# A change to a kernel

A Trainium2 kernel in Tile for eight cores. Each change is traced through the code before it is run; then its result is given, and at the end why.

## The inputs

From the reference program:

~~~python
kernel_name = 'mk_seq_preln_d1_jaxref_r8_61f6dc'
_drawn_inputs = setup_float32
def setup_float32(seed: int=0):
    np.random.seed(seed)
    _w = jnp.asarray
    def _L0_attn_setup():
        import jax, jax.numpy as jnp
        import numpy as np
        N_HEADS = 16
        HEAD_DIM = 64
        ROPE_THETA = 10000.0
        EPS = 1e-06
        def _rmsnorm(x, w):
            rms = jnp.sqrt(jnp.mean(jnp.square(x), axis=-1, keepdims=True) + EPS)
            return x / rms * w
        def _rope(x, cos, sin):
            x1, x2 = jnp.split(x, 2, axis=-1)
            return jnp.concatenate([x1 * cos - x2 * sin, x1 * sin + x2 * cos], axis=-1)
        key = jax.random.key(0)
        ks = jax.random.split(key, 3)
        B, T, C = (2, 256, 128)
        x = jax.random.normal(ks[0], (B, T, C), dtype=jnp.float32)
        wqkv = jax.random.normal(ks[1], (3 * N_HEADS * HEAD_DIM, C), dtype=jnp.float32) * C ** (-0.5)
        wo = jax.random.normal(ks[2], (C, N_HEADS * HEAD_DIM), dtype=jnp.float32) * (N_HEADS * HEAD_DIM) ** (-0.5)
        q_norm_w = jnp.ones((HEAD_DIM,), dtype=jnp.float32)
        k_norm_w = jnp.ones((HEAD_DIM,), dtype=jnp.float32)
        return {'x': x, 'wqkv': wqkv, 'wo': wo, 'q_norm_w': q_norm_w, 'k_norm_w': k_norm_w}
    _L0_attn_in = _L0_attn_setup()
    def _L0_ffn_setup():
        import math
        import jax, jax.numpy as jnp
        import numpy as np
        NUM_EXPERTS = 16
        TOP_K = 2
        CAPACITY_FACTOR = 1.25
        key = jax.random.key(0)
        k1, k2, k3, k4 = jax.random.split(key, 4)
        d, dff, E = (128, 512, NUM_EXPERTS)
        x = jax.random.normal(k1, (4, 256, d), dtype=jnp.float32)
        router_w = jax.random.normal(k2, (E, d), dtype=jnp.float32) * d ** (-0.5)
        router_b = jnp.zeros((E,), dtype=jnp.float32)
        w1 = jax.random.normal(k3, (E, d, dff), dtype=jnp.float32) * 0.02
        b1 = jnp.zeros((E, dff), dtype=jnp.float32)
        w2 = jax.random.normal(k4, (E, dff, d), dtype=jnp.float32) * 0.02
        b2 = jnp.zeros((E, d), dtype=jnp.float32)
        return {'x': x, 'router_w': router_w, 'router_b': router_b, 'w1': w1, 'b1': b1, 'w2': w2, 'b2': b2}
    _L0_ffn_in = _L0_ffn_setup()
    _d = {'L0_attn_x': _L0_attn_in['x'], 'L0_attn_wqkv': _L0_attn_in['wqkv'], 'L0_attn_wo': _L0_attn_in['wo'], 'L0_attn_q_norm_w': _L0_attn_in['q_norm_w'], 'L0_attn_k_norm_w': _L0_attn_in['k_norm_w'], 'L0_ffn_router_w': _L0_ffn_in['router_w'], 'L0_ffn_router_b': _L0_ffn_in['router_b'], 'L0_ffn_w1': _L0_ffn_in['w1'], 'L0_ffn_b1': _L0_ffn_in['b1'], 'L0_ffn_w2': _L0_ffn_in['w2'], 'L0_ffn_b2': _L0_ffn_in['b2']}
    _x0 = _d['L0_attn_x']
    _d['L0_attn_x'] = jax.random.normal(jax.random.fold_in(jax.random.key(0), 1), (8, 512, 128), dtype=_x0.dtype)
    del _x0
    return _d
def setup_float32(seed=0):
    import zlib
    import numpy as np
    out = dict(_drawn_inputs(seed))
    spreads = {'L0_attn_q_norm_w': (1.0, 0.2),
     'L0_attn_k_norm_w': (1.0, 0.2),
     'L0_ffn_router_b': (0.0, 0.294),
     'L0_ffn_b1': (0.0, 0.455),
     'L0_ffn_b2': (0.0, 0.1)}
    factors = {}
    for name, (base, spread) in spreads.items():
        noise = np.random.default_rng([zlib.crc32(name.encode()), seed]).standard_normal(out[name].shape)
        drawn = base * np.exp(spread * noise) if base else spread * noise
        out[name] = jnp.asarray(drawn.astype(out[name].dtype))
    for name, factor in factors.items():
        out[name] = (out[name] * factor).astype(out[name].dtype)
    return out
def setup_inputs():
    return {k: jnp.asarray(v).astype(jnp.bfloat16) for k, v in setup_float32(0).items()}
~~~

## The kernel

This version passes the check below.

~~~python
import numpy as np
import ml_dtypes
import concourse.bass as bass
import concourse.tile as tile
from concourse import mybir
BF = mybir.dt.bfloat16
F32 = mybir.dt.float32
ALU = mybir.AluOpType
ACTF = mybir.ActivationFunctionType
AX = mybir.AxisListType
T, C, H, D, E, F = 512, 128, 16, 64, 16, 512
NT = T // 128
CAP = 640
def input_shard_spec():
    return {"L0_attn_x": (("core_a", "core_b", "hbm"), None, None)}
def _consts():
    p = np.arange(128)
    ident = np.eye(128)
    blk = (p[:, None] // 32 == p[None, :] // 32) / 64.0
    tri = (p[None, :] >= p[:, None]).astype(np.float64)
    su = (p[:, None] < p[None, :]).astype(np.float64)
    ones = np.ones((128, 128))
    ind = (p[:, None] // 32 == np.arange(4)[None, :]) / 64.0
    pad = np.zeros((128, 4))
    inv = 1.0 / 10000.0 ** (np.arange(0, 64, 2, dtype=np.float32) / 64)
    fr = np.arange(T, dtype=np.float32)[None, :] * inv[p % 32][:, None]
    allc = np.concatenate([ident, blk, tri, su, ones, ind, pad, np.cos(fr), np.sin(fr)], 1)
    return allc.astype(ml_dtypes.bfloat16)
def kernel(tc: tile.TileContext, ins: dict, outs: list) -> None:
    nc = tc.nc
    x, wqkv, wo = ins["L0_attn_x"], ins["L0_attn_wqkv"], ins["L0_attn_wo"]
    qw, kw = ins["L0_attn_q_norm_w"], ins["L0_attn_k_norm_w"]
    rw, rb = ins["L0_ffn_router_w"], ins["L0_ffn_router_b"]
    w1, b1, w2, b2 = ins["L0_ffn_w1"], ins["L0_ffn_b1"], ins["L0_ffn_w2"], ins["L0_ffn_b2"]
    out = outs[0]
    cb_d = nc.inline_tensor(_consts(), name="kconst_bf")
    rm_d = nc.inline_tensor(np.tril(np.ones((8, 8), np.float32), -1), name="kconst_rank")
    idf_d = nc.inline_tensor(np.eye(128, dtype=np.float32), name="kconst_idf")
    from contextlib import ExitStack
    ET = mybir.EngineType
    with ExitStack() as st:
        cp = st.enter_context(tc.sbuf_pool(name="const", bufs=1))
        wk = st.enter_context(tc.sbuf_pool(name="work", bufs=2))
        st.enter_context(tc.manual_schedule(engines={ET.PE, ET.Activation, ET.DVE, ET.Pool}))
        ps = ExitStack()
        ps_s = ps.enter_context(tc.psum_pool(name="ps_s", bufs=2))
        ps_o = ps.enter_context(tc.psum_pool(name="ps_o", bufs=1))
        ps_m = ps.enter_context(tc.psum_pool(name="ps_m", bufs=2))
        V, S, P, X = nc.vector, nc.scalar, nc.gpsimd, nc.tensor
        zt = cp.tile([128, 512], BF, name="zt")
        V.memset(zt[:], 0.0)
        def warm(n):
            pw = ps_m.tile([128, 512], F32, name="m")
            for _ in range(n):
                X.matmul(pw[:], zt[:, 0:128], zt[:], start=True, stop=True)
        warm(8)
        xs = cp.tile([128, NT, C], BF, name="xs")
        nc.sync.dma_start(out=xs[:], in_=x.rearrange("b (p j) c -> p (b j) c", j=NT))
        wrow = cp.tile([4, 32], BF, name="wrow")
        S.dma_start(out=wrow[0:2, :], in_=qw.rearrange("(h i) -> h i", h=2))
        S.dma_start(out=wrow[2:4, :], in_=kw.rearrange("(h i) -> h i", h=2))
        S.preload_act_table_set("natural_log_exp_and_others")
        cb = cp.tile([128, 648], BF, name="cb")
        nc.sync.dma_start(out=cb[:], in_=cb_d[:, 0:648])
        wqk = cp.tile([128, 4, 2, 2, C], BF, name="wqk")
        def load_qk(g):
            for n in range(2):
                for h in range(2):
                    src = wqkv[1024 * n + 256 * g:1024 * n + 256 * g + 256, :].rearrange("(j h i) c -> h j i c", j=4, h=2)[h]
                    nc.sync.dma_start(out=wqk[:, g, n, h, :], in_=src)
        load_qk(0)
        cs = cp.tile([128, 1024], BF, name="cs")
        nc.sync.dma_start(out=cs[:], in_=cb_d[:, 648:648 + 1024])
        wvs = cp.tile([128, 8, C], BF, name="wvs")
        nc.sync.dma_start(out=wvs[:], in_=wqkv[2048:3072, :].rearrange("(n p) c -> p n c", p=128))
        for g in range(1, 4):
            load_qk(g)
        wosb = cp.tile([128, 8, 128], BF, name="wosb")
        nc.sync.dma_start(out=wosb[:], in_=wo.rearrange("c (n e) -> c n e", e=128))
        b1sb = cp.tile([64, 128], BF, name="b1sb")
        nc.sync.dma_start(out=b1sb[:], in_=b1.rearrange("e (k f) -> (e k) f", f=128))
        idf = cp.tile([128, 128], F32, name="idf")
        nc.sync.dma_start(out=idf[:], in_=idf_d[:, :])
        rwsb = cp.tile([16, C], BF, name="rwsb")
        nc.sync.dma_start(out=rwsb[:], in_=rw[:, :])
        rbs = cp.tile([1, E], BF, name="rbs")
        nc.sync.dma_start(out=rbs[:], in_=rb.rearrange("(o e) -> o e", o=1))
        b2sb = cp.tile([16, 128], BF, name="b2sb")
        nc.sync.dma_start(out=b2sb[:], in_=b2[:, :])
        w1sb = cp.tile([128, E, F], BF, name="w1sb")
        w2sb = cp.tile([128, E, 4, C], BF, name="w2sb")
        for q in range(4):
            nc.sync.dma_start(out=w1sb[:, 4 * q:4 * q + 4], in_=w1.rearrange("e d f -> d e f")[:, 4 * q:4 * q + 4])
            nc.sync.dma_start(out=w2sb[:, 4 * q:4 * q + 4], in_=w2.rearrange("e (k p) d -> p e k d", p=128)[:, 4 * q:4 * q + 4])
        ident, blk, tri, su, ones = (cb[:, 128 * i:128 * i + 128] for i in range(5))
        cos, sin = cs[:, 0:512], cs[:, 512:1024]
        pid = nc.gpsimd.partition_id()
        rmask = cp.tile([128, 8], F32, name="rmask")
        nc.gpsimd.dma_start(out=rmask[:], in_=rm_d[bass.ds(pid, 1), :].broadcast_to([128, 8]))
        va = cp.tile([128, NT, H, 65], BF, name="va")
        P.memset(va[:, :, :, 64:65], 1.0)
        st6 = wk.tile([128, NT, 6], F32, name="l1st")
        mv = wk.tile([128, NT, 2], F32, name="l1mv")
        rs = wk.tile([128, NT], F32, name="l1rs")
        for t in range(NT):
            V.bn_stats(out=st6[:, t, :], in_=xs[:, t, :])
        for t in range(NT):
            V.bn_aggr(out=mv[:, t, :], in_=st6[:, t, :])
        S.activation(out=rs[:], in_=mv[:, :, 1], func=ACTF.Ln, bias=1e-5)
        S.activation(out=rs[:], in_=rs[:], func=ACTF.Exp, scale=-0.5)
        wexp = cp.tile([4, 4, 32], BF, name="wexp")
        V.tensor_copy(wexp[:], wrow[:].unsqueeze(1).broadcast_to([4, 4, 32]))
        wf = cp.tile([128, 4], F32, name="wf")
        pr = ps_m.tile([128, 4], F32, name="m")
        X.matmul(pr[:], wexp[:].rearrange("k j i -> k (j i)"), ident[0:4, 0:4], start=True, stop=True)
        xn = cp.tile([128, NT, C], BF, name="xn")
        for t in range(NT):
            (V if t < 3 else P).tensor_scalar(out=xn[:, t, :], in0=xs[:, t, :], scalar1=mv[:, t, 0:1], scalar2=rs[:, t:t + 1], op0=ALU.subtract, op1=ALU.mult)
        S.copy(wf[:], pr[:])
        tab = cp.tile([128, 4, 2, 512], BF, name="tab")
        def table(eng, i):
            tr, hf = ((cos, 0), (sin, 1), (sin, 0), (cos, 1))[i]
            for n in range(2):
                eng.tensor_scalar(out=tab[:, i, n, :], in0=tr, scalar1=wf[:, 2 * n + hf:2 * n + hf + 1], scalar2=0.125 if n == 0 else 1.0, op0=ALU.mult, op1=ALU.mult)
        wqT = cp.tile([128, 4, 2, 2, 128], BF, name="wqT")
        def trans_qk(g, evac):
            pw = ps_m.tile([128, 512], BF, name="m")
            for n in range(4):
                X.transpose(pw[:, 128 * n:128 * n + 128], wqk[:, g, n // 2, n % 2, :], ident)
            evac(wqT[:, g].rearrange("c n h m -> c (n h m)"), pw[:])
        xT = cp.tile([128, T], BF, name="xT")
        pt = ps_m.tile([128, 512], BF, name="m")
        for t in range(NT):
            X.transpose(pt[:, 128 * t:128 * t + 128], xn[:, t, :], ident)
        V.tensor_copy(xT[:].rearrange("c (p j) -> c j p", j=NT), pt[:].rearrange("c (j p) -> c j p", j=NT))
        trans_qk(0, S.copy)
        table(P, 1)
        table(V, 0)
        table(V, 2)
        table(V, 3)
        wvT = cp.tile([128, 1024], BF, name="wvT")
        def trans_v(b, evac):
            pw = ps_m.tile([128, 512], BF, name="m")
            for n in range(4):
                X.transpose(pw[:, 128 * n:128 * n + 128], wvs[:, 4 * b + n, :], ident)
            evac(wvT[:, 512 * b:512 * b + 512], pw[:])
        def v_proj(t, b, evac):
            pv = ps_m.tile([128, 512], F32, name="m")
            X.matmul(pv[:], xT[:, 128 * t:128 * t + 128], wvT[:, 512 * b:512 * b + 512], start=True, stop=True)
            evac(va[:, t, 8 * b:8 * b + 8, 0:64], pv[:].rearrange("p (h d) -> p h d", d=64))
        woT = cp.tile([128, 8, 128], BF, name="woT")
        rwT = cp.tile([128, 16], F32, name="rwT")
        b1T = cp.tile([128, 64], F32, name="b1T")
        def trans_wo(b, evac):
            pw = ps_m.tile([128, 512], BF, name="m")
            for n in range(4):
                X.transpose(pw[:, 128 * n:128 * n + 128], wosb[:, 4 * b + n, :], ident)
            evac(woT[:, 4 * b:4 * b + 4].rearrange("c n e -> c (n e)"), pw[:])
        def trans_small():
            pr = ps_m.tile([128, 16], BF, name="m")
            X.transpose(pr[:], rwsb[:], ident[0:16, 0:16])
            V.tensor_copy(rwT[:], pr[:])
            pr = ps_m.tile([128, 64], BF, name="m")
            X.transpose(pr[:], b1sb[:], ident[0:64, 0:64])
            V.tensor_copy(b1T[:], pr[:])
        oT = cp.tile([128, 8, T], BF, name="oT")
        RAa = cp.tile([128, 4, 2, 512], BF, name="RAa")
        RBa = cp.tile([128, 4, 2, 512], BF, name="RBa")
        offs = [0, 512, 896, 1152]
        G = [dict() for _ in range(4)]
        def proj(g, hf, evq, evk):
            d = G[g]
            qkx = d["qk%d" % hf] = wk.tile([128, 2, 512], BF, name="qk%d" % hf)
            for n, ev in enumerate((evq, evk)):
                pq = ps_m.tile([128, 512], F32, name="m")
                X.matmul(pq[:], wqT[:, g, n, hf, :], xT[:], start=True, stop=True)
                ev(qkx[:, n, :], pq[:])
        def square(g, hf):
            d = G[g]
            sq = d["sq%d" % hf] = wk.tile([128, 2, 512], BF, name="sq%d" % hf)
            V.tensor_mul(sq[:], d["qk%d" % hf][:], d["qk%d" % hf][:])
        def rope(g):
            d = G[g]
            A, B = d["qk0"], d["qk1"]
            d["t"] = ta, tb, td, te = [wk.tile([128, 2, 512], BF, name=nm) for nm in ("ta", "tb", "td", "te")]
            P.tensor_mul(tb[:], B[:], tab[:, 1])
            V.tensor_mul(ta[:], A[:], tab[:, 0])
            V.tensor_mul(td[:], A[:], tab[:, 2])
            V.tensor_mul(te[:], B[:], tab[:, 3])
        def ssq(g, n):
            d = G[g]
            d["p%d" % n] = pss = ps_m.tile([128, 512], F32, name="m")
            for hf in range(2):
                X.matmul(pss[:], blk, d["sq%d" % hf][:, n, :], start=hf == 0, stop=hf == 1)
        def ln(g, n):
            d = G[g]
            if n == 0:
                d["ln"] = wk.tile([128, 2, 512], F32, name="ln")
            S.activation(out=d["ln"][:, n, :], in_=d["p%d" % n][:], func=ACTF.Ln, bias=1e-6)
        def rstd(g):
            d = G[g]
            d["rr"] = wk.tile([128, 2, 512], BF, name="rr")
            S.activation(out=d["rr"][:], in_=d["ln"][:], func=ACTF.Exp, scale=-0.5)
        def fin_a(g):
            d = G[g]
            ta, tb, td, te = d["t"]
            V.tensor_add(td[:], td[:], te[:])
        def fin_b(g, eng):
            ta, tb, td, te = G[g]["t"]
            eng.tensor_sub(ta[:], ta[:], tb[:])
        def fin_c(g):
            d = G[g]
            ta, tb, td, te = d["t"]
            V.tensor_mul(RBa[:, g], td[:], d["rr"][:])
            V.tensor_mul(RAa[:, g], ta[:], d["rr"][:])
        def scores(g, j):
            d = G[g]
            if j == 0:
                d["pT"] = wk.tile([128, 4, 1280], BF, name="pT")
            pT = d["pT"]
            w = T - 128 * j
            sp = [ps_s.tile([128, 2, 512], F32, name="s") for _ in range(2)]
            for hf, R in enumerate((RBa, RAa)):
                for h in range(4):
                    b = 32 * h
                    X.matmul(sp[h // 2][:, h % 2, 0:w], R[b:b + 32, g, 1, 128 * j:128 * j + 128], R[b:b + 32, g, 0, 128 * j:T], start=hf == 0, stop=hf == 1, tile_position=(b, 0))
            for hp in range(2):
                S.activation(out=pT[:, 2 * hp:2 * hp + 2, offs[j]:offs[j] + w], in_=sp[hp][:, :, 0:w], func=ACTF.Exp)
        def sel(g, j):
            v = G[g]["pT"][:, :, offs[j]:offs[j] + 128]
            P.affine_select(out=v, in_=v, pattern=[[0, 4], [1, 128]], compare_op=ALU.is_ge, fill=0.0, base=0, channel_multiplier=-1)
        def pv(g, i):
            d = G[g]
            if i == 0:
                d["ob"] = wk.tile([128, 4, 4, 64], BF, name="ob")
            if i % 2 == 0:
                d["po"] = ps_o.tile([128, 2, 512], F32, name="o")
            pov = d["po"][:, :, 0:260].rearrange("p u (h d) -> p u h d", d=65)
            for h in range(4):
                for j in range(i + 1):
                    o = offs[j] + 128 * (i - j)
                    X.matmul(pov[:, i % 2, h, :], d["pT"][:, h, o:o + 128], va[:, j, 4 * g + h, :], start=j == 0, stop=j == i)
        def norm(g, ip):
            d = G[g]
            pov = d["po"][:, :, 0:260].rearrange("p u (h d) -> p u h d", d=65)
            rd = wk.tile([128, 2, 4], F32, name="rd")
            V.reciprocal(rd[:], pov[:, :, :, 64])
            V.tensor_mul(d["ob"][:, 2 * ip:2 * ip + 2], pov[:, :, :, 0:64], rd[:].unsqueeze(3).broadcast_to([128, 2, 4, 64]))
        def pvt(g, ip, last=False):
            d = G[g]
            pt = ps_m.tile([128, 2, 256], BF, name="m")
            for i in range(2):
                for n in range(2):
                    X.transpose(pt[:, n, 128 * i:128 * i + 128], d["ob"][:, 2 * ip + i, 2 * n:2 * n + 2, :].rearrange("p h d -> p (h d)"), ident)
            V.tensor_copy(oT[:, 2 * g:2 * g + 2, 256 * ip:256 * ip + 256], pt[:])
        vc, sc = V.tensor_copy, S.copy
        def proj2(g, hf, pool, nm, evac):
            d = G[g]
            qkx = d["qk%d" % hf] = wk.tile([128, 2, 512], BF, name="qk%d" % hf)
            pq = pool.tile([128, 2, 512], F32, name=nm)
            for n in range(2):
                X.matmul(pq[:, n, :], wqT[:, g, n, hf, :], xT[:], start=True, stop=True)
            evac(qkx[:], pq[:])
        def v_pair(t, b, evac):
            pv = ps_o.tile([128, 2, 512], F32, name="o")
            for u in range(2):
                X.matmul(pv[:, u, :], xT[:, 128 * (t + u):128 * (t + u) + 128], wvT[:, 512 * b:512 * b + 512], start=True, stop=True)
            evac(va[:, t:t + 2, 8 * b:8 * b + 8, 0:64], pv[:].rearrange("p t (h d) -> p t h d", d=64))
        d = G[0]
        proj2(0, 0, ps_s, "s", sc)
        proj2(0, 1, ps_s, "s", vc)
        trans_qk(1, sc)
        square(0, 0)
        d["sq1"] = wk.tile([128, 2, 512], BF, name="sq1")
        S.activation(out=d["sq1"][:], in_=d["qk1"][:], func=ACTF.Square)
        rope(0)
        warm(3)
        trans_v(0, sc)
        ssq(0, 0)
        ssq(0, 1)
        ln(0, 0)
        ln(0, 1)
        rstd(0)
        fin_a(0)
        fin_b(0, V)
        fin_c(0)
        proj2(1, 0, ps_o, "o", sc)
        proj(1, 1, sc, sc)
        square(1, 0)
        square(1, 1)
        trans_qk(2, sc)
        warm(6)
        def wo_part(lo, hi, px, stop=False):
            for t in range(NT):
                for n in range(lo, hi):
                    X.matmul(px[:, t, :], oT[:, n, t:T:NT], woT[:, n, :], start=n == 0 and t == 0, stop=stop and t == NT - 1 and n == hi - 1)
        px = None
        for g in range(4):
            n, m, p = g + 1, g + 2, g - 1
            scores(g, 0)
            if n < 4:
                ssq(n, 0)
                ssq(n, 1)
                rope(n)
                ln(n, 0)
                ln(n, 1)
                fin_b(n, P)
            sel(g, 0)
            if p >= 1:
                pvt(p - 1, 1)
            if p >= 0:
                pv(p, 0)
                pv(p, 1)
                norm(p, 0)
            else:
                v_pair(0, 0, sc)
            if g == 3:
                trans_small()
            scores(g, 1)
            if n < 4:
                rstd(n)
                fin_a(n)
            sel(g, 1)
            if p >= 0:
                pv(p, 2)
                pv(p, 3)
                if g == 3:
                    norm(p, 1)
                pvt(p, 0)
            else:
                v_pair(2, 0, sc)
            if g == 1:
                trans_qk(3, vc)
            scores(g, 2)
            if m < 4:
                proj(m, 0, sc, vc)
            sel(g, 2)
            if n < 4:
                fin_c(n)
            if m < 4:
                square(m, 0)
            if g == 1:
                trans_v(1, sc)
            if g == 2:
                v_proj(0, 1, sc)
                v_proj(1, 1, vc)
                trans_wo(0, sc)
            if g == 3:
                pvt(p, 1)
                pv(3, 0)
                pv(3, 1)
                norm(3, 0)
                px = ps_m.tile([128, NT, C], F32, name="m")
                wo_part(0, 4, px)
            scores(g, 3)
            sel(g, 3)
            if m < 4:
                proj(m, 1, sc, vc)
                square(m, 1)
            if g == 2:
                v_proj(2, 1, sc)
                v_proj(3, 1, vc)
                trans_wo(1, sc)
            if p >= 0 and g < 3:
                norm(p, 1)
            if g == 3:
                wo_part(4, 6, px)
        pv(3, 2)
        pv(3, 3)
        norm(3, 1)
        pvt(3, 0)
        pvt(3, 1)
        x2 = cp.tile([128, NT, C], F32, name="x2")
        xn2 = cp.tile([128, NT, C], F32, name="xn2")
        st6 = wk.tile([128, NT, 6], F32, name="l2st")
        mv = wk.tile([128, NT, 2], F32, name="l2mv")
        rs = wk.tile([128, NT], F32, name="l2rs")
        wo_part(6, 8, px, True)
        V.tensor_add(x2[:], px[:], xs[:])
        for t in range(NT):
            V.bn_stats(out=st6[:, t, :], in_=x2[:, t, :])
        for t in range(NT):
            V.bn_aggr(out=mv[:, t, :], in_=st6[:, t, :])
        S.activation(out=rs[:], in_=mv[:, :, 1], func=ACTF.Ln, bias=1e-5)
        S.activation(out=rs[:], in_=rs[:], func=ACTF.Exp, scale=-0.5)
        S.preload_act_table_set("gelu_and_others")
        for t in range(NT):
            (P if t == 0 else V).tensor_scalar(out=xn2[:, t, :], in0=x2[:, t, :], scalar1=mv[:, t, 0:1], scalar2=rs[:, t:t + 1], op0=ALU.subtract, op1=ALU.mult)
        x2Tf = cp.tile([128, T], F32, name="x2Tf")
        x2T = cp.tile([128, T], BF, name="x2T")
        pt = ps_m.tile([128, 512], F32, name="m")
        for t in (1, 2, 3, 0):
            X.transpose(pt[:, 128 * t:128 * t + 128], xn2[:, t, :], idf[:])
        S.copy(x2T[:], pt[:])
        V.tensor_copy(x2Tf[:], pt[:])
        ps.close()
        ps_h = st.enter_context(tc.psum_pool(name="ps_h", bufs=4))
        ps_y = st.enter_context(tc.psum_pool(name="ps_y", bufs=3))
        ps_r = st.enter_context(tc.psum_pool(name="ps_r", bufs=1))
        HT = {}
        def up(e, k):
            if k == 0:
                HT[e] = wk.tile([128, 4, T], BF, name="hT")
            ph = ps_h.tile([128, 512], F32, name="h")
            X.matmul(ph[:], w1sb[:, e, 128 * k:128 * k + 128], x2T[:], start=True, stop=True)
            S.activation(out=HT[e][:, k, :], in_=ph[:], func=ACTF.Gelu, bias=b1T[:, 4 * e + k:4 * e + k + 1])
        PY = {}
        def down(e, t):
            if t == 0:
                PY[e] = ps_y.tile([128, NT, C], F32, name="y")
            for k in range(4):
                X.matmul(PY[e][:, t, :], HT[e][:, k, 128 * t:128 * t + 128], w2sb[:, e, k, :], start=k == 0, stop=k == 3)
        def accum(e):
            for t in range(NT):
                V.scalar_tensor_tensor(out=acc[:, t, :], in0=PY[e][:, t, :], scalar=gt[:, t, e:e + 1], in1=acc[:, t, :], op0=ALU.mult, op1=ALU.add)
        for k in range(4):
            up(0, k)
        pl = ps_r.tile([128, NT, E], F32, name="r")
        for t in range(NT):
            X.matmul(pl[:, t, :], ones[0:1, :], rbs[:], start=True, stop=False)
            X.matmul(pl[:, t, :], x2Tf[:, 128 * t:128 * t + 128], rwT[:], start=False, stop=True)
        lg = cp.tile([128, NT, E], F32, name="lg")
        V.tensor_copy(lg[:], pl[:])
        m8 = cp.tile([128, NT, 8], F32, name="m8")
        for t in range(NT):
            V.max(out=m8[:, t, :], in_=lg[:, t, :])
        mask = cp.tile([128, NT, E], BF, name="mask")
        V.tensor_tensor(out=mask[:], in0=lg[:], in1=m8[:, :, 1:2].broadcast_to([128, NT, E]), op=ALU.is_ge)
        lsh = cp.tile([128, NT, E], F32, name="lsh")
        ms = cp.tile([128, NT], F32, name="ms")
        V.tensor_add(ms[:], m8[:, :, 0], m8[:, :, 1])
        V.scalar_tensor_tensor(out=lsh[:], in0=ms[:].unsqueeze(2).broadcast_to([128, NT, E]), scalar=-0.5, in1=lg[:], op0=ALU.mult, op1=ALU.add)
        pos = cp.tile([128, NT, E], F32, name="pos")
        pm = cp.tile([128, NT, E], F32, name="pm")
        den = cp.tile([128, NT], F32, name="den")
        gt = cp.tile([128, NT, E], F32, name="gt")
        acc = cp.tile([128, NT, C], F32, name="acc")
        pe_ = cp.tile([128, NT, E], F32, name="pe_")
        cnt = cp.tile([128, E], F32, name="cnt")
        call = cp.tile([128, 8, E], F32, name="call")
        def router_a():
            S.activation(out=pe_[:], in_=lsh[:], func=ACTF.Tanh)
            pc = ps_r.tile([128, E], F32, name="r")
            for t in range(NT):
                X.matmul(pc[:], ones, mask[:, t, :], start=t == 0, stop=t == NT - 1)
            V.tensor_copy(cnt[:], pc[:])
            with tc.collective(replica_groups=[list(range(8))], shared_outs=[call[:]], sems=1) as cc:
                (recv,) = cc.sems
                inc = cc.remote_dma_broadcast_einops(call[:], cnt[:], remote_sem=recv, repeat="R p f -> S p R f")
                cc.wait_inc(recv, inc, acquire=[call[:]])
            pp = ps_r.tile([128, NT, E], F32, name="r")
            for t in range(NT):
                for u in range(NT):
                    X.matmul(pp[:, t, :], su, mask[:, u, :], start=u == 0, stop=t == 0 and u == NT - 1)
                for u in range(t):
                    X.matmul(pp[:, t, :], ident, mask[:, u, :], start=False, stop=u == t - 1)
            V.tensor_copy(pos[:], pp[:])
            V.scalar_tensor_tensor(out=pm[:], in0=pe_[:], scalar=1.0, in1=mask[:], op0=ALU.add, op1=ALU.mult)
            V.reduce_sum(out=den[:], in_=pm[:], axis=AX.X)
        def router_b():
            cm = cp.tile([128, 8, E], F32, name="cm")
            V.tensor_mul(cm[:], call[:], rmask[:].unsqueeze(2).broadcast_to([128, 8, E]))
            off = cp.tile([128, E], F32, name="off")
            V.reduce_sum(out=off[:], in_=cm[:].rearrange("p r e -> p e r"), axis=AX.X)
            V.tensor_add(pos[:], pos[:], off[:].unsqueeze(1).broadcast_to([128, NT, E]))
            V.scalar_tensor_tensor(out=gt[:], in0=pos[:], scalar=float(CAP), in1=pm[:], op0=ALU.is_lt, op1=ALU.mult)
            ks = cp.tile([128, NT], F32, name="ks")
            V.reduce_sum(out=ks[:], in_=gt[:], axis=AX.X)
            V.scalar_tensor_tensor(out=ks[:], in0=den[:], scalar=1e-9, in1=ks[:], op0=ALU.mult, op1=ALU.add)
            V.reciprocal(ks[:], ks[:])
            V.tensor_mul(gt[:], gt[:], ks[:].unsqueeze(2).broadcast_to([128, NT, E]))
        def router_c():
            gT = cp.tile([16, T], BF, name="gT")
            pg = ps_r.tile([16, T], F32, name="r")
            for t in range(NT):
                X.transpose(pg[:, 128 * t:128 * t + 128], gt[:, t, :], idf[:])
            V.tensor_copy(gT[:], pg[:])
            pb = ps_r.tile([128, NT, C], F32, name="r")
            for t in range(NT):
                X.matmul(pb[:, t, :], gT[:, 128 * t:128 * t + 128], b2sb[:], start=True, stop=True)
            V.tensor_add(acc[:], pb[:], x2[:])
        for k in range(4):
            up(1, k)
        for e in range(E):
            for t in range(NT):
                if e and e + 1 < E:
                    up(e + 1, t)
                down(e, t)
            if e == 0:
                router_a()
            if e == 2:
                router_b()
                router_c()
                accum(0)
                accum(1)
                accum(2)
            if e > 2:
                accum(e)
        ob_ = cp.tile([128, NT, C], BF, name="ob_")
        V.tensor_copy(ob_[:], acc[:])
        every = cp.tile([128, 8, NT * C], BF, name="every")
        with tc.collective(replica_groups=[list(range(8))], shared_outs=[every[:]], sems=1) as cc:
            (recv,) = cc.sems
            inc = cc.remote_dma_broadcast_einops(every[:], ob_[:].rearrange("p t c -> p (t c)"), remote_sem=recv, repeat="R p f -> S p R f")
            cc.wait_inc(recv, inc, acquire=[every[:]])
        ov = out.rearrange("b (p j) c -> p b (j c)", j=NT)
        for r in range(2):
            nc.sync.dma_start(out=ov[:, 4 * r:4 * r + 4], in_=every[:, 4 * r:4 * r + 4])
~~~

## The check

Each version is built for the chip and then run in the instruction-level simulator with its race detector on. The run must end, and the outputs must be finite and agree with the reference within bounds. A version can fail by a data race, a semaphore race, a deadlock, NaN or inf, wrong values, a read of memory that it has not written, or a refusal by the build. The simulator fills memory that was never written with NaN and refuses most reads of bytes that still belong to an earlier tile. Tile gives a tile its slot at its first write; tiles of one tag take their slots in the order in which the code first writes them, while other ready work may be reordered; a deadlock over slots is found when the kernel is built.

## Change 1, to the kernel above

~~~diff
--- before.py
+++ after.py
@@ -5,12 +5,14 @@
 from concourse import mybir
 BF = mybir.dt.bfloat16
 F32 = mybir.dt.float32
+I32 = mybir.dt.int32
 ALU = mybir.AluOpType
 ACTF = mybir.ActivationFunctionType
 AX = mybir.AxisListType
 T, C, H, D, E, F = 512, 128, 16, 64, 16, 512
 NT = T // 128
 CAP = 640
+LIMIT = 60.0
 def input_shard_spec():
     return {"L0_attn_x": (("core_a", "core_b", "hbm"), None, None)}
 def _consts():
@@ -40,7 +42,8 @@
     ET = mybir.EngineType
     with ExitStack() as st:
         cp = st.enter_context(tc.sbuf_pool(name="const", bufs=1))
-        wk = st.enter_context(tc.sbuf_pool(name="work", bufs=2))
+        wks = ExitStack()
+        wk = wks.enter_context(tc.sbuf_pool(name="work", bufs=2))
         st.enter_context(tc.manual_schedule(engines={ET.PE, ET.Activation, ET.DVE, ET.Pool}))
         ps = ExitStack()
         ps_s = ps.enter_context(tc.psum_pool(name="ps_s", bufs=2))
@@ -294,6 +297,18 @@
             for t in range(NT):
                 for n in range(lo, hi):
                     X.matmul(px[:, t, :], oT[:, n, t:T:NT], woT[:, n, :], start=n == 0 and t == 0, stop=stop and t == NT - 1 and n == hi - 1)
+        am = cp.tile([4, 1], BF, name="am")
+        V.tensor_reduce(out=am[:], in_=wrow[:], op=ALU.max, axis=AX.X, apply_absolute_value=True)
+        pam = ps_m.tile([1, 4], F32, name="m")
+        X.matmul(pam[:], am[:], ident[0:4, 0:4], start=True, stop=True)
+        amx = cp.tile([1, 4], F32, name="amx")
+        V.tensor_copy(amx[:], pam[:])
+        bq = cp.tile([1, 2], F32, name="bq")
+        V.reduce_max(out=bq[:], in_=amx[:].rearrange("o (n h) -> o n h", n=2), axis=AX.X)
+        bd2 = cp.tile([1, 1], F32, name="bd2")
+        V.tensor_mul(bd2[:], bq[:, 0:1], bq[:, 1:2])
+        flag = cp.tile([1, 1], I32, name="flag")
+        V.tensor_scalar(out=flag[:], in0=bd2[:], scalar1=LIMIT / 8.0, scalar2=None, op0=ALU.is_gt)
         px = None
         for g in range(4):
             n, m, p = g + 1, g + 2, g - 1
@@ -316,6 +331,7 @@
                 v_pair(0, 0, sc)
             if g == 3:
                 trans_small()
+                unsafe = nc.values_load(flag[:], engines=(ET.PE, ET.Activation, ET.DVE, ET.Pool), min_val=0, max_val=1)
             scores(g, 1)
             if n < 4:
                 rstd(n)
@@ -376,6 +392,51 @@
         mv = wk.tile([128, NT, 2], F32, name="l2mv")
         rs = wk.tile([128, NT], F32, name="l2rs")
         wo_part(6, 8, px, True)
+        fks = ExitStack()
+        fk = fks.enter_context(tc.sbuf_pool(name="fall", bufs=1))
+        with tc.If(unsafe > 0):
+            with tc.For_i(0, 4, 1) as gi:
+                Rg = fk.tile([128, 2, 2, 512], BF, name="fR")
+                V.tensor_copy(Rg[:, 0], RAa[:, bass.ds(gi, 1)].rearrange("p g n t -> p (g n) t"))
+                V.tensor_copy(Rg[:, 1], RBa[:, bass.ds(gi, 1)].rearrange("p g n t -> p (g n) t"))
+                vg = fk.tile([128, NT, 4, 65], BF, name="fv")
+                for j in range(NT):
+                    V.tensor_copy(vg[:, j], va[:, j, bass.ds(gi * 4, 4), :])
+                fob = fk.tile([128, 4, 4, 64], BF, name="ob")
+                for i in range(NT):
+                    w = 128 * (i + 1)
+                    for h in range(4):
+                        b = 32 * h
+                        sp = ps_s.tile([128, 2, 512], F32, name="s")
+                        for hf in range(2):
+                            X.matmul(sp[:, 0, 0:w], Rg[b:b + 32, hf, 0, 128 * i:128 * i + 128], Rg[b:b + 32, hf, 1, 0:w], start=hf == 0, stop=hf == 1, tile_position=(b, 0))
+                        sb = fk.tile([128, 512], F32, name="fs")
+                        V.tensor_copy(sb[:, 0:w], sp[:, 0, 0:w])
+                        P.affine_select(out=sb[:, w - 128:w], in_=sb[:, w - 128:w], pattern=[[-1, 128]], compare_op=ALU.is_ge, fill=-1e30, base=0, channel_multiplier=1)
+                        nm = fk.tile([128, 1], F32, name="fm")
+                        V.reduce_max(out=nm[:], in_=sb[:, 0:w], axis=AX.X)
+                        V.tensor_scalar(out=nm[:], in0=nm[:], scalar1=-1.0, scalar2=None, op0=ALU.mult)
+                        pb_ = fk.tile([128, 512], BF, name="fp")
+                        S.activation(out=pb_[:, 0:w], in_=sb[:, 0:w], func=ACTF.Exp, bias=nm[:])
+                        ptp = ps_o.tile([128, 512], BF, name="o")
+                        for j in range(i + 1):
+                            X.transpose(ptp[:, 128 * j:128 * j + 128], pb_[:, 128 * j:128 * j + 128], ident)
+                        pts = fk.tile([128, 512], BF, name="ft")
+                        V.tensor_copy(pts[:, 0:w], ptp[:, 0:w])
+                        po = ps_s.tile([128, 2, 512], F32, name="s")
+                        for j in range(i + 1):
+                            X.matmul(po[:, 0, 0:65], pts[:, 128 * j:128 * j + 128], vg[:, j, h, :], start=j == 0, stop=j == i)
+                        rd = fk.tile([128, 1], F32, name="frd")
+                        V.reciprocal(rd[:], po[:, 0, 64:65])
+                        V.tensor_scalar(out=fob[:, i, h], in0=po[:, 0, 0:64], scalar1=rd[:], scalar2=None, op0=ALU.mult)
+                for ip in range(2):
+                    pt = ps_m.tile([128, 2, 256], BF, name="m")
+                    for i in range(2):
+                        for n in range(2):
+                            X.transpose(pt[:, n, 128 * i:128 * i + 128], fob[:, 2 * ip + i, 2 * n:2 * n + 2, :].rearrange("p h d -> p (h d)"), ident)
+                    V.tensor_copy(oT[:, bass.ds(gi * 2, 2), 256 * ip:256 * ip + 256], pt[:])
+            wo_part(0, 8, px, True)
+        fks.close()
         V.tensor_add(x2[:], px[:], xs[:])
         for t in range(NT):
             V.bn_stats(out=st6[:, t, :], in_=x2[:, t, :])
@@ -394,13 +455,16 @@
         S.copy(x2T[:], pt[:])
         V.tensor_copy(x2Tf[:], pt[:])
         ps.close()
+        wks.close()
+        mp = st.enter_context(tc.sbuf_pool(name="moe", bufs=1))
+        hp = st.enter_context(tc.sbuf_pool(name="hp", bufs=2))
         ps_h = st.enter_context(tc.psum_pool(name="ps_h", bufs=4))
         ps_y = st.enter_context(tc.psum_pool(name="ps_y", bufs=3))
         ps_r = st.enter_context(tc.psum_pool(name="ps_r", bufs=1))
         HT = {}
         def up(e, k):
             if k == 0:
-                HT[e] = wk.tile([128, 4, T], BF, name="hT")
+                HT[e] = hp.tile([128, 4, T], BF, name="hT")
             ph = ps_h.tile([128, 512], F32, name="h")
             X.matmul(ph[:], w1sb[:, e, 128 * k:128 * k + 128], x2T[:], start=True, stop=True)
             S.activation(out=HT[e][:, k, :], in_=ph[:], func=ACTF.Gelu, bias=b1T[:, 4 * e + k:4 * e + k + 1])
@@ -419,25 +483,25 @@
         for t in range(NT):
             X.matmul(pl[:, t, :], ones[0:1, :], rbs[:], start=True, stop=False)
             X.matmul(pl[:, t, :], x2Tf[:, 128 * t:128 * t + 128], rwT[:], start=False, stop=True)
-        lg = cp.tile([128, NT, E], F32, name="lg")
+        lg = mp.tile([128, NT, E], F32, name="lg")
         V.tensor_copy(lg[:], pl[:])
-        m8 = cp.tile([128, NT, 8], F32, name="m8")
+        m8 = mp.tile([128, NT, 8], F32, name="m8")
         for t in range(NT):
             V.max(out=m8[:, t, :], in_=lg[:, t, :])
-        mask = cp.tile([128, NT, E], BF, name="mask")
+        mask = mp.tile([128, NT, E], BF, name="mask")
         V.tensor_tensor(out=mask[:], in0=lg[:], in1=m8[:, :, 1:2].broadcast_to([128, NT, E]), op=ALU.is_ge)
-        lsh = cp.tile([128, NT, E], F32, name="lsh")
-        ms = cp.tile([128, NT], F32, name="ms")
+        lsh = mp.tile([128, NT, E], F32, name="lsh")
+        ms = mp.tile([128, NT], F32, name="ms")
         V.tensor_add(ms[:], m8[:, :, 0], m8[:, :, 1])
         V.scalar_tensor_tensor(out=lsh[:], in0=ms[:].unsqueeze(2).broadcast_to([128, NT, E]), scalar=-0.5, in1=lg[:], op0=ALU.mult, op1=ALU.add)
-        pos = cp.tile([128, NT, E], F32, name="pos")
-        pm = cp.tile([128, NT, E], F32, name="pm")
-        den = cp.tile([128, NT], F32, name="den")
-        gt = cp.tile([128, NT, E], F32, name="gt")
-        acc = cp.tile([128, NT, C], F32, name="acc")
-        pe_ = cp.tile([128, NT, E], F32, name="pe_")
-        cnt = cp.tile([128, E], F32, name="cnt")
-        call = cp.tile([128, 8, E], F32, name="call")
+        pos = mp.tile([128, NT, E], F32, name="pos")
+        pm = mp.tile([128, NT, E], F32, name="pm")
+        den = mp.tile([128, NT], F32, name="den")
+        gt = mp.tile([128, NT, E], F32, name="gt")
+        acc = mp.tile([128, NT, C], F32, name="acc")
+        pe_ = mp.tile([128, NT, E], F32, name="pe_")
+        cnt = mp.tile([128, E], F32, name="cnt")
+        call = mp.tile([128, 8, E], F32, name="call")
         def router_a():
             S.activation(out=pe_[:], in_=lsh[:], func=ACTF.Tanh)
             pc = ps_r.tile([128, E], F32, name="r")
@@ -458,19 +522,19 @@
             V.scalar_tensor_tensor(out=pm[:], in0=pe_[:], scalar=1.0, in1=mask[:], op0=ALU.add, op1=ALU.mult)
             V.reduce_sum(out=den[:], in_=pm[:], axis=AX.X)
         def router_b():
-            cm = cp.tile([128, 8, E], F32, name="cm")
+            cm = mp.tile([128, 8, E], F32, name="cm")
             V.tensor_mul(cm[:], call[:], rmask[:].unsqueeze(2).broadcast_to([128, 8, E]))
-            off = cp.tile([128, E], F32, name="off")
+            off = mp.tile([128, E], F32, name="off")
             V.reduce_sum(out=off[:], in_=cm[:].rearrange("p r e -> p e r"), axis=AX.X)
             V.tensor_add(pos[:], pos[:], off[:].unsqueeze(1).broadcast_to([128, NT, E]))
             V.scalar_tensor_tensor(out=gt[:], in0=pos[:], scalar=float(CAP), in1=pm[:], op0=ALU.is_lt, op1=ALU.mult)
-            ks = cp.tile([128, NT], F32, name="ks")
+            ks = mp.tile([128, NT], F32, name="ks")
             V.reduce_sum(out=ks[:], in_=gt[:], axis=AX.X)
             V.scalar_tensor_tensor(out=ks[:], in0=den[:], scalar=1e-9, in1=ks[:], op0=ALU.mult, op1=ALU.add)
             V.reciprocal(ks[:], ks[:])
             V.tensor_mul(gt[:], gt[:], ks[:].unsqueeze(2).broadcast_to([128, NT, E]))
         def router_c():
-            gT = cp.tile([16, T], BF, name="gT")
+            gT = mp.tile([16, T], BF, name="gT")
             pg = ps_r.tile([16, T], F32, name="r")
             for t in range(NT):
                 X.transpose(pg[:, 128 * t:128 * t + 128], gt[:, t, :], idf[:])
@@ -496,9 +560,9 @@
                 accum(2)
             if e > 2:
                 accum(e)
-        ob_ = cp.tile([128, NT, C], BF, name="ob_")
+        ob_ = mp.tile([128, NT, C], BF, name="ob_")
         V.tensor_copy(ob_[:], acc[:])
-        every = cp.tile([128, 8, NT * C], BF, name="every")
+        every = mp.tile([128, 8, NT * C], BF, name="every")
         with tc.collective(replica_groups=[list(range(8))], shared_outs=[every[:]], sems=1) as cc:
             (recv,) = cc.sems
             inc = cc.remote_dma_broadcast_einops(every[:], ob_[:].rearrange("p t c -> p (t c)"), remote_sem=recv, repeat="R p f -> S p R f")
~~~

### Trace

1. The diff, hunk by hunk.
   - New names `I32` and `LIMIT = 60.0`.
   - `wk` moves to its own stack `wks`.
   - Before the group loop: `am`, `pam` (tag "m" of `ps_m`), `amx`, `bq`, `bd2` and an int32 `flag`.
   - At `g == 3`: `values_load` of `flag` on PE, Activation, DVE and Pool.
   - After `wo_part(6, 8, px, True)`: pool `fall` and an `If` holding a `For_i` over four groups, which recomputes attention into `oT` and `px` through tags "s", "o" and "m".
   - `wks.close()` follows `ps.close()`. Pools `moe` (bufs 1) and `hp` (bufs 2) open, and the router tiles, `hT`, `call`, `ob_` and `every` move into them.

2. The flag chain. `wrow` is [4,32] bf16: two q rows and two k rows, written by the two `S.dma_start` lines and already read by `wexp`. The reduce takes the absolute maximum along the free axis, giving `am` [4,1]. A maximum adds nothing, and the selected bf16 value is exact in bf16. The matmul has K=4, M=1, N=4 and writes `pam` [1,4] in fp32, so `lhsT.T @ rhs` is the row of four maxima. Both operands start at partition 0. `V.tensor_copy` moves it to SBUF, the max over pairs gives `bq` [1,2], and the product is `bd2`. DVE reads only one PSUM tensor here. Every shape closes.

3. Which value does `flag` take? The threshold is 60/8 = 7.5. The norm weights are `exp(0.2 * noise)` over 64 draws. Even three standard deviations on both sides give about 1.82 * 1.82 = 3.3. Passing 7.5 would need two exponents summing to 2.01, about ten standard deviations in all. `is_gt` yields 0, exactly held in int32, so the branch is skipped on this data, within `min_val=0, max_val=1`.

4. Does the extra "m" tile block a ring of two slots? The order is `trans_qk(2)`, `warm(6)`, `pam`, then `scores(0, 0)` on tag "s", then `ssq(1, 0)` and `ssq(1, 1)`. `pam` needs `am`, which sits on DVE behind `square(1, 1)`, which needs the ScalarE evacuations of projection group 1. All of these precede it in program order and none needs `pam`. Its reader is the next DVE copy but one, so the slot is released before the second ssq tile needs it. No cycle appears.

5. The load at `g == 3`. `flag` was written before g = 0. The four engines read it as a tracked tile read, so the dependence on the DVE write is Tile's. The branch encloses instructions of PE, ScalarE, DVE and Pool only. How the builder treats SP at this `If` is not in the printed lines.

6. Slots inside the branch, since it is built even if skipped. `px` still holds one "m" slot; `pt` in the `ip` loop uses the other, evacuated by DVE before the second `pt`. Tag "s" alternates: `sp`, `po`, `sp`, `po`, each read by DVE before the slot returns. `ptp` on "o" is one tile, copied to `pts` before the next head. The previous owners of "s" and "o" (`scores(3, 3)` and `pv(3, 2)`) have all their readers before the branch. Closed.

7. Operand legality there. For i = 0, w = 128; for i = 3, w = 512, one bank of fp32. `Rg[b:b + 32, hf, 0, ...]` has K = 32 at row b with `tile_position=(b, 0)`; index 0 is q and 1 is k, as in `scores`. Each head gets its own PSUM tile, so two row tiles do not write one tile. The Pool select works on `sb` in SBUF, not PSUM, and keeps p - f >= 0 on the diagonal block. `bf16` transposes go to a bf16 PSUM tile. `vg[:, j]` is [128,4,65] on both sides. `fob[:, i, h]` is [128,64], like `po[:, 0, 0:64]`.

8. The rewrite of `px`. `wo_part(0, 8, px, True)` starts only at t = 0, n = 0. The Trainium skill's PSUM page says that such a first matmul clears the whole 2 KiB bank's bits, and later matmuls overwrite where clear. `px` is 4*128*4 = 2048 bytes, one bank, so the recomputation replaces the old sum. If the branch is skipped, the earlier complete sum stays for `V.tensor_add(x2[:], px[:], xs[:])`.

9. Space. The constants without the moved tiles come to about 107 KB per partition; `work` without `hT` is about 2 * 35.1 = 70 KB; `fall` adds 4096+2080+2048+2048+1024+1024 and small ones, about 12.3 KB. The peak is near 190 KB against 208 KiB (about 213 KB). After both closes, `moe` (about 15 KB) and `hp` (8 KB) reuse the freed range. The margin is wide.

10. Closing order and late reads. `fks` opens last and closes first, before `wks`. Is any `work` tile read after `wks.close()`? `mv` and `rs` are last read by the `xn2` lines, before the close; `st6` earlier. `HT` now comes from `hp`. `rmask`, `x2`, `b1T`, `rwT` and `idf` stay in `cp`. None is left behind.

11. Reused bytes. `hT`, `lg` and the rest can overlay old `pT`, `qk0` or `ta` bytes. Their last readers are PE and DVE instructions traced before; Tile's release per tile depends on all accessors, so a first write in the new pool follows them. The same applies to `ps_h` after `ps.close()`.

12. Remote writes. `call` and `every` now lie in bytes that a slower core may still use as `work` when a peer reaches `router_a`. Could a peer's broadcast land early? Both are named in `shared_outs`, and a collective sends ready signals for which its peers wait. The ready signal belongs to the local ownership of those bytes, so it follows the old tile's release. `call` and `every` are separate `moe` tiles, so the second broadcast does not hit the first's reader. `wait_inc` with `acquire` still guards both reads.

13. Activation tables. The branch uses Exp, in the set already active with Ln; the Gelu preload stays after the second Exp. No new function leaves the sets used.

14. Weighing. The arithmetic path on this data is unchanged, and slots, shapes, space and pool order close. The riskiest new access is the peers' write of `call` into former `work` bytes, closed by `shared_outs=[call[:]]`. What remains is the builder's handling of a four-engine `If` around a `For_i`, which no printed line decides against. The forecast is a pass.

Verdict before the run: it passes the check (chance of passing: 71 in 100).

### Result

The version deadlocked.

~~~text
concourse.bass_interp.DeadlockException: Deadlock detected!
Tile m_1414 (needed by I-993, BassTileLoopBlock from kernel.py::398) is waiting for a slot of tag 'm' (without tag= or offset=, a tile's tag is its name) of pool 'ps_m' (bufs=2); only 1 of that tag's slots is held (by m_894), but this control-flow block can't start until as many are free as its body uses.
If the tiles on a line above must be live at the same time, raise bufs= for their tag or give some of them another tag.
Core 0 deadlocked waiting for tile slot m_1414 (space=PSUM, bytes=262144, tag=Some("m_ps_m_109")) in instruction I-993
Core 0, ins I-1426, InstMatmult from kernel.py::299 deadlocked waiting for instruction I-1419, InstTensorCopy from kernel.py::437 to complete in instruction I-1426
Core 0, ins I-1426, InstMatmult from kernel.py::299 deadlocked waiting for instruction I-1425, InstTensorCopy from kernel.py::437 to complete in instruction I-1426
Core 0, ins I-1426, InstMatmult from kernel.py::299 deadlocked waiting for instruction I-993, BassTileLoopBlock from kernel.py::398 to start in instruction I-1426
Core 0, ins I-1427, InstMatmult from kernel.py::299 deadlocked waiting for instruction I-1426, InstMatmult from kernel.py::299 to start in instruction I-1427
Core 0, ins I-1428, InstMatmult from kernel.py::299 deadlocked waiting for instruction I-1427, InstMatmult from kernel.py::299 to start in instruction I-1428
Core 0, ins I-1429
~~~

## Trying a fix

The message names the `For_i` over `gi`, I-993, which cannot start: it needs as many free "m" slots of `ps_m` (bufs=2) as its body uses, and `m_894` holds one. The tile live there is `px`, allocated at g == 3 and read after the branch by `V.tensor_add(x2[:], px[:], xs[:])`. The body's `ip` loop calls `ps_m.tile` twice, so it asks for two slots with one free. Step 6 counted them as taken one after another, but the block wants them free before it starts. I-1426, the matmul of `wo_part(0, 8, px, True)`, merely waits behind it. The message is cut after I-1429. A repair must make the body use one "m" slot. The three PSUM pools already fill all eight banks, so another slot is not available; one `pt` serving both values of `ip` suffices. Tags "s" and "o" have no owner carried across the loop.

~~~diff
--- before.py
+++ after.py
@@ -430,6 +430,6 @@
                         V.reciprocal(rd[:], po[:, 0, 64:65])
                         V.tensor_scalar(out=fob[:, i, h], in0=po[:, 0, 0:64], scalar1=rd[:], scalar2=None, op0=ALU.mult)
+                pt = ps_m.tile([128, 2, 256], BF, name="m")
                 for ip in range(2):
-                    pt = ps_m.tile([128, 2, 256], BF, name="m")
                     for i in range(2):
                         for n in range(2):
~~~

The loop body now takes one "m" slot and one is free beside `px`. The second round of transposes overwrites `pt` after the DVE copy of the first, a tracked dependence with no cycle, and no bank is added. The first fault may hide another in how the four-engine `If` encloses a `For_i`, or in the bytes that `moe` takes over for remote writes. Neither is decided by a printed line, so a pass is favoured with some doubt. Chance of passing: 72 in 100.

The patched version was refused by the build.

~~~text
ValueError: tc.If if_I-992: instruction I-3656 in arm block tile_context_88_test_kernel_if_I-992_true executes on engine SP, but the condition value is only available on Activation, DVE, PE, Pool — engines without the condition value skip the If's arms entirely, so this work would never execute and anything synchronizing with it would deadlock at the join. Make the condition value available on SP (e.g. values_load(..., engines=...) or alloc_registers(..., engines=...) that include it), or move this work out of the If.
~~~

### A second try, on top of the first

The first fault is gone: no slot of tag "m" is missed now, and a second fault that it hid shows. The build finds I-3656 on engine SP inside the true arm of the `If` I-992, whose condition exists only on Activation, DVE, PE and Pool. No printed line of the arm issues work on SP: its calls are on `V`, `P`, `S` and `X`. I-3656 is therefore likely part of the `For_i` over `gi`, whose back edge is a barrier of all five engines. An SP without `unsafe` would skip the arm and leave the others waiting at that barrier. This is the point left open in steps 5 and 14. The change's `values_load` of `flag` lists only four engines. SP must hold the value too; adding it there keeps the loop as written.

~~~diff
--- before.py
+++ after.py
@@ -332,5 +332,5 @@
             if g == 3:
                 trans_small()
-                unsafe = nc.values_load(flag[:], engines=(ET.PE, ET.Activation, ET.DVE, ET.Pool), min_val=0, max_val=1)
+                unsafe = nc.values_load(flag[:], engines=(ET.PE, ET.Activation, ET.DVE, ET.Pool, ET.SP), min_val=0, max_val=1)
             scores(g, 1)
             if n < 4:
~~~

All five engines then hold `unsafe`, so SP enters or skips the arm together with the others, and the refusal has no ground left. The load on SP waits for the DVE write of `flag`, which depends on early DMAs only, so no cycle arises. No slot or byte is added. The remaining risks are the remote writes into bytes that `work` held before and a further refusal behind this one; a pass is more likely than not. Chance of passing: 76 in 100.

The patched version passed the check.

The pass confirms that a loop body with one "m" tile is admitted and that loading `unsafe` on SP removes the refusal; the patched version was not run on a chip. By step 3 `flag` is 0 on the check's data, so the arm is skipped and the values that it computes are not tested. Both faults are cured for the check. Hoisting `pt` gives up separate tiles for the two rounds. That I-3656 belongs to the back edge is a guess. "which depends on early DMAs only" is false: `flag` also waits for the PE matmul into `pam`. "A repair must make the body use one "m" slot" is too strict: the body may also use none, with `pt` under another tag, which the message itself offers.

## Why change 1 failed

The first rule comes from the first message: a control-flow block whose tiles of a tag hold no slot yet, like this `For_i`, starts only when as many slots of that tag are free as its body uses (never more than `bufs`). Before the change no such block stood here. `px` and the tiles of `pvt` shared the two "m" slots in straight-line code, where one free slot can serve tile after tile.

The second rule comes from the build's refusal. An engine that has any instruction in an arm of a `tc.If` needs the condition value, because an engine without it skips the arms entirely. The calls in the arm name four engines, but an instruction on SP stands there as well. By default the back edge of a Tile loop is a barrier of all engines, so the `For_i` is its likely source. The original kernel had no `If`, and so needed no condition on any engine.

On a chip. The build stops while the instructions are being ordered, so no program exists and nothing reaches a chip.

The trace in hindsight. Step 6 failed: "`px` still holds one "m" slot; `pt` in the `ip` loop uses the other, evacuated by DVE before the second `pt`." It found the held slot, then let the two `pt` tiles take turns in the other, as in straight-line code. Counting `name="m"` in the body against `bufs=2` less the live `px` shows the shortage before any run.

Step 5 failed too: "The branch encloses instructions of PE, ScalarE, DVE and Pool only." The second run found one on SP. The step read the calls and left out what the loop itself may add; its next sentence kept the question of SP open, and step 14 gave that question too little weight. Step 14 also repeats the false finding of step 6 when it says that the slots close.

Step 8 is true: `px` is rewritten inside the branch and read after it.

Step 4 has a small slip: the reader of `pam` is the next DVE instruction after the reduce into `am`, not "the next DVE copy but one". Its finding is unaffected.

To carry over. When a change puts a loop or conditional block into Tile code, count for each pool tag the slots its body uses (its tiles, but never more than `bufs`), and compare them with `bufs` less the tiles that stay live across the block without being used in it, as `px` does across the `For_i` here; turn-taking inside the body does not lower that number at entry. Then list the engines that work in each arm, those of a loop's barrier included, and load the condition on all of them.
